# A change to a kernel

A Trainium2 kernel in raw Bass. Each change is traced through the code before it is run; then its result is given, and at the end why.

## The inputs

From the reference program:

~~~python
kernel_name = 'mk_gnn_preln_d4_gnn_r16_4f8170'
~~~

The reference program's inputs, by name, type and shape:

~~~text
x: float32 [625, 512]
src: int32 [20000]
dst: int32 [20000]
edge_attr_4: float32 [20000, 4]
edge_attr_64: float32 [20000, 64]
edge_attr_8: float32 [20000, 8]
edge_type_8: int32 [20000]
edge_weight: float32 [20000]
L0_gnn_W: float32 [512, 1024]
L0_gnn_b: float32 [512]
L1_gnn_basis0: float32 [4, 512, 512]
L1_gnn_comp0: float32 [8, 4]
L1_gnn_bias0: float32 [512]
L1_gnn_loop0: float32 [512, 512]
L1_gnn_basis1: float32 [4, 512, 512]
L1_gnn_comp1: float32 [8, 4]
L1_gnn_bias1: float32 [512]
L1_gnn_loop1: float32 [512, 512]
L2_gnn_W_up0: float32 [128, 128]
L2_gnn_W_up1: float32 [128, 128]
L2_gnn_W_mlp1: float32 [8, 64]
L2_gnn_W_mlp2: float32 [64, 64]
L2_gnn_W_mlp3: float32 [64, 64]
L2_gnn_W_mlp4: float32 [64, 512]
L2_gnn_W_out0: float32 [256, 128]
L2_gnn_W_out1: float32 [256, 128]
L3_gnn_W1: float32 [1088, 512]
L3_gnn_b1: float32 [512]
L3_gnn_W2: float32 [512, 512]
L3_gnn_b2: float32 [512]
L3_gnn_W3: float32 [1024, 512]
L3_gnn_b3: float32 [512]
L3_gnn_W4: float32 [512, 512]
L3_gnn_b4: float32 [512]
L3_gnn_gamma: float32 [512]
L3_gnn_beta: float32 [512]
~~~

## The kernel

This version passes the check below. Parts that the changes do not touch are left out, as marked.

~~~python
import numpy as np
import concourse.bass as bass
from concourse import mybir
from contextlib import ExitStack
FP32 = mybir.dt.float32
BF16 = mybir.dt.bfloat16
FP16 = mybir.dt.float16
I32 = mybir.dt.int32
U32 = mybir.dt.uint32
ALU = mybir.AluOpType
ACT = mybir.ActivationFunctionType
AX = mybir.AxisListType
P = 128
NODES, D, EDGES = 625, 512, 20000
NB, BN = 5, 125
EP = 125
# ... lines 17 to 25 left out
Y, WEIGHT = 0, 4
RELS, BASES = 8, 4
MUL, HID = 128, 64
CELL = 16
# ... lines 30 to 33 left out
PT = 2 * NI
# ... lines 35 to 37 left out
COEFS = 2 * BASES
# ... lines 39 to 41 left out
EPS = 1e-5
LIMIT = 20.0
GROWN = float(np.exp(LIMIT))
class Program:
    def __init__(self, nc, args, out):
        self.nc, self.inp, self.out = nc, args, out
        self.keep = ExitStack()
    def sb(self, name, shape, dt=FP32, ctx=None):
        return (ctx or self.keep).enter_context(self.nc.sbuf_tensor(name, shape, dt))
def constants(pg):
    nc = pg.nc
    pg.iota_free = pg.sb("iota_free", [P, P])
    pg.iota_src = pg.sb("iota_src", [P, PW], FP16)
    pg.iota_lane = pg.sb("iota_lane", [P, PT], BF16)
    pg.iota16 = pg.sb("iota16", [P, P], BF16)
    pg.lane_no = pg.sb("lane_no", [P, 1])
    pg.ident = pg.sb("ident", [P, P])
# ... lines 59 to 64 stand in the diff
    pg.dst_in_block = pg.sb("dst_in_block", [P, NT])
    pg.block_of_tile = pg.sb("block_of_tile", [P, NT])
    pg.block_of_group = pg.sb("block_of_group", [1, NG], I32)
    pg.slot_row = pg.sb("slot_row", [EP, EC], U32)
    pg.x = pg.sb("x", [BN, NB, D])
    pg.x_stats = pg.sb("x_stats", [BN, NB, 6])
    pg.h_room = pg.sb("h", [P, NB, D])
    pg.h = pg.h_room[0:BN, :, :]
    pg.hT = pg.sb("hT", [P, D // P, NODES])
    pg.sorted = nc.dram_tensor("sorted_records", [NT * P, RECORD], FP32).ap()
    pg.pair_keep, pg.pair_once = ExitStack(), ExitStack()
    pg.pairs = pg.sb("pairs", [P, NB, COEFS + 1, PW], ctx=pg.pair_keep)
    pg.edge_record = pg.sb("edge_record", [P, LANDED, RECORD], ctx=pg.pair_keep)
    pg.pair_src = pg.sb("pair_src", [P, PT], ctx=pg.pair_once)
    pg.pair_cell = pg.sb("pair_cell", [P, PT, CELL], BF16, pg.pair_once)
    pg.pair_high = pg.sb("pair_high", [P, PT, COEFS + 1], BF16, pg.pair_once)
    pg.pair_rest = pg.sb("pair_rest", [P, PT, COEFS], FP16, pg.pair_once)
    pg.pair_lane = pg.sb("pair_lane", [EP, EC], ctx=pg.pair_once)
    pg.pair_tile = pg.sb("pair_tile", [EP, EC], ctx=pg.pair_once)
    pg.key_part = pg.sb("key_part", [EP, 2, EC], ctx=pg.pair_once)
    pg.weight_part = pg.sb("weight_part", [EP, 3, EC], ctx=pg.pair_once)
    pg.late_ends = pg.sb("late_ends", [EP, EC - EARLY, 2], ctx=pg.pair_once)
    pg.column_of_item = pg.sb("column_of_item", [1, NI], I32, pg.pair_once)
    room = pg.pairs[:, :, :, :].rearrange("p s n d -> p (s n d)")
    late, rank, empty = (EC - EARLY) * RECORD, EC * BUCKETS, NT * RECORD // 5
    pg.late_record = room[0:EP, 0:late].rearrange("p (j r) -> p j r", r=RECORD)
    pg.bucket_rank = room[0:EP, late:late + rank].rearrange("p (b j) -> p b j", j=EC)
    pg.blank = room[:, late + rank:late + rank + empty]
    halves = room[0:EP, late + rank + empty:late + rank + empty + rank].bitcast(BF16)
    pg.first_in_row = halves[:, 0:rank].rearrange("p (b j) -> p b j", j=EC)
    pg.bucket_mine = halves[:, rank:2 * rank].rearrange("p (b j) -> p b j", j=EC)
    used = late + rank + empty + rank
    pg.bucket_slot = room[0:EP, used:used + rank].rearrange("p (j b) -> p j b", b=BUCKETS)
    pg.emptied = pg.keep.enter_context(nc.semaphore("emptied"))
    pg.x_in = pg.keep.enter_context(nc.semaphore("x_in"))
    pg.record_in = pg.keep.enter_context(nc.semaphore("late_record_in"))
    pg.scattered = pg.keep.enter_context(nc.semaphore("record_scattered"))
    pg.arrived = [pg.keep.enter_context(nc.semaphore(f"arrived{b}")) for b in range(RING * TG)]
    pg.landed = [0] * (RING * TG)
    with nc.semaphore("filled") as filled, nc.Block() as block:
        @block.gpsimd
        def _(pool):
# ... lines 107 to 111 left out
                           allow_small_or_imprecise_dtypes=True)
            nc.gpsimd.iota(pg.iota16[:, :], [[1, P]], base=0, channel_multiplier=0,
                           allow_small_or_imprecise_dtypes=True)
# ... lines 115 to 120 stand in the diff
            nc.gpsimd.affine_select(out=pg.ident[:, :], in_=pg.ident[:, :], compare_op=ALU.not_equal, fill=1.0,
                                    base=0, pattern=[[-1, P]], channel_multiplier=1).then_inc(filled, 1)
            pool.wait_ge(filled, 3)
            nc.gpsimd.tensor_copy(pg.ident16[:, :], pg.ident[:, :])
            nc.gpsimd.affine_select(out=pg.before[:, :], in_=pg.ones[:, :], compare_op=ALU.is_gt, fill=0.0,
                                    base=0, pattern=[[1, P]], channel_multiplier=-1)
def place_edges(pg):
    nc = pg.nc
    with ExitStack() as ctx:
        edge_values = pg.h_room[0:EP, :, :].rearrange("p b d -> p (b d)")[:, 0:14 * EC].rearrange("p (n j) -> p n j", j=EC)
        src, rel, dst, block_of, in_block, sub, low, weight, key1, slot, unit = (edge_values[:, n, :] for n in range(11))
# ... lines 132 to 164 left out
        sem = {n: ctx.enter_context(nc.semaphore(n)) for n in
               ("dst_in", "ints_in", "record_in", "blanked", "kept", "iota_done", "chain",
                "rows_counted", "rows_summed", "ints_read", "weight_read", "weight_rounded", "weight_part", "weight_left", "tables_made", "tables_turned")}
        block = ctx.enter_context(nc.Block())
        records = pg.inp["edge_floats"].rearrange("(p j) r -> p j r", j=EC)
        @block.sync
        def _(sp):
            sp.dma_start(ints[:, 1, :], pg.inp["dst"].rearrange("(p j) -> p j", j=EC)).then_inc(sem["dst_in"], 16)
            for n, name in ((0, "src"), (2, "edge_type_8")):
                sp.dma_start(ints[:, n, :], pg.inp[name].rearrange("(p j) -> p j", j=EC)).then_inc(sem["ints_in"], 16)
            sp.dma_start(pg.edge_record[0:EP, 0:EARLY, :], records[:, 0:EARLY, :]).then_inc(sem["record_in"], 16)
            sp.dma_start(late[:, :, :], records[:, EARLY:EC, :]).then_inc(sem["record_in"], 16)
            sp.wait_ge(sem["record_in"], 32)
            sp.wait_ge(sem["blanked"], 1)
            empty = pg.sorted.rearrange("t r -> (t r)").rearrange("(n p f) -> n p f", n=5, p=P)
            for n in range(5):
                sp.dma_start(empty[n, :, :], blank[:, :]).then_inc(pg.emptied, 16)
            sp.dma_start(pg.x[:, :, :], pg.inp["x"].rearrange("(b p) d -> p b d", p=BN)).then_inc(pg.x_in, 16)
            sp.wait_ge(sem["ints_in"], 32)
        @block.gpsimd
        def _(pool):
            nc.gpsimd.iota(bucket_no[:, :], [[1, BUCKETS]], base=0, channel_multiplier=0,
                           allow_small_or_imprecise_dtypes=True)
            nc.gpsimd.memset(zero[:, :], 0.0)
            nc.gpsimd.memset(unit_size[:, :], 32768.0)
            nc.gpsimd.iota(group_no[:, :], [[1, NG]], base=0, channel_multiplier=0,
                           allow_small_or_imprecise_dtypes=True).then_inc(sem["iota_done"], 1)
            for n in range(2):
                pool.wait_ge(sem["weight_part"], n + 1)
                rest = weight if n == 0 else pg.weight_part[:, 2, :]
                nc.gpsimd.tensor_tensor(pg.weight_part[:, 2, :], rest[:, :], pg.weight_part[:, n, :],
                                        ALU.subtract).then_inc(sem["weight_left"], 1)
        @block.scalar
        def _(act):
            def fill(to, value):
                parts, size = to.shape
                return nc.scalar.activation(to, pg.ones[0:parts, 0:1].broadcast_to([parts, size]), ACT.Copy,
                                            scale=float(value))
# ... lines 203 to 226 left out
        def _(pe):
            pe.wait_ge(sem["rows_counted"], 1)
            nc.tensor.matmul(row_ps[0:EP, 0:BUCKETS], pg.before[0:EP, 0:EP], in_row[:, :], start=True, stop=True)
            nc.tensor.matmul(row_ps[:, 64:64 + BUCKETS], pg.ones[0:EP, :], in_row[:, :],
                             start=True, stop=True).then_inc(sem["rows_summed"], 1)
            pe.wait_ge(sem["tables_made"], 1)
            nc.tensor.matmul(table_ps[0:1, 0:P], bucket_of[:, :], pg.ident[:, :], start=True,
                             stop=True).then_inc(sem["tables_turned"], 1)
        @block.vector
        def _(dve):
# ... lines 237 to 239 left out
                ins.then_inc(sem["chain"], 1)
                dve.wait_ge(sem["chain"], done[0])
# ... lines 242 to 325 left out
            nc.vector.scalar_tensor_tensor(out=pg.pair_tile[:, :], in0=unit[:, :], scalar=-2.0,
                                           in1=slot_i[:, :], op0=ALU.mult, op1=ALU.add)
# ... lines 328 to 337 left out
            nc.vector.tensor_reduce(bucket_of[:, :], reached[:, :], AX.X, ALU.add).then_inc(sem["tables_made"], 1)
            dve.wait_ge(sem["tables_turned"], 1)
            nc.vector.tensor_scalar(pg.column_of_item[:, :], table_ps[0:1, 0:NI], float(BUCKETS - 1), float(CELL),
# ... lines 341 to 346 stand in the diff
        key_hot = pg.sb("pair_key_hot", [EP, 4, 2, P], FP16, ctx)
        weight_hot = pg.sb("pair_weight_hot", [EP, 4, 3, P], BF16, ctx)
        comp = pg.sb("pair_comp", [P, 2, RELS * BASES], ctx=ctx)
# ... lines 350 to 352 left out
        low = room[:, (RELS + 2) * PT:(RELS + 2) * PT + PT // 2].bitcast(BF16)
        key, filled, key_i = room[:, 0:PT], room[:, PT:2 * PT], room[:, 2 * PT:3 * PT].bitcast(I32)
        part_i = room[:, 3 * PT:6 * PT].bitcast(I32).rearrange("p (n t) -> p n t", t=PT)
        room_T = pg.hT[:, :, :].rearrange("p f n -> p (f n)")
        zero = room_T[:, 0:2 * PT]
        pg.minus_src = room_T[:, PT * COEFS:PT * (COEFS + 1)]
        coef = room_T[:, 0:PT * COEFS].rearrange("p (t n) -> p t n", n=COEFS)
        slots_ps = ctx.enter_context(nc.psum_tensor("pair_slots_ps", [P, 3, 512], FP32))
        lanes_hot, keys_hot, weights_hot, free, zeroed, placed, comp_in, chain = (
# ... lines 362 to 367 stand in the diff
            for c in range(2):
                sp.dma_start(comp[:, c, :], row_on_all(pg.inp[f"L1_gnn_comp{c}"].rearrange("r b -> (r b)"), P))\
                    .then_inc(comp_in, 16)
            sp.wait_ge(comp_in, 32)
            sp.wait_ge(pg.x_in, 16)
        @block.gpsimd
        def _(pool):
            nc.gpsimd.memset(zero[:, :], 0.0).then_inc(zeroed, 1)
            pool.wait_ge(pg.emptied, 16 * 5)
            scatter_records(pg, range(0, EARLY))
# ... lines 378 to 400 left out
        def _(act):
            with act.Fori(0, EC // STRIDE) as i:
                for n in range(STRIDE):
                    s = n % 4
                    j = STRIDE * i + n
                    act.wait_ge(lanes_hot, j + 1)
                    act.wait_ge(free, j + 1)
                    for c in range(3):
# ... lines 409 to 414 stand in the diff
            for n in range(4):
                nc.scalar.activation(pairs[:, n * size:(n + 1) * size], pg.ones[:, 0:1].broadcast_to([P, size]),
                                     ACT.Copy, scale=0.0)
        @block.vector
        def _(dve):
            done = [0]
            def link(ins):
                done[0] += 1
                ins.then_inc(chain, 1)
                dve.wait_ge(chain, done[0])
            with dve.Fori(0, EC // STRIDE) as i:
                for n in range(STRIDE):
# ... lines 427 to 433 left out
                    for c in range(2):
                        last = nc.vector.tensor_scalar(key_hot[:, s, c, :], pg.iota_lane[0:EP, 0:P],
# ... lines 436 to 441 stand in the diff
                                                in1=key[:, :], op0=ALU.mult, op1=ALU.add))
            nc.vector.tensor_scalar(filled[:, :], key[:, :], 0.0, None, ALU.is_gt)
# ... lines 444 to 446 left out
            nc.vector.tensor_copy(pg.pair_high[:, :, COEFS], filled[:, :])
# ... lines 448 to 451 left out
            nc.vector.tensor_copy(low[:, :], part_i[:, 0, :])
            nc.vector.tensor_copy(rel[:, :], part_i[:, 1, :])
            nc.vector.tensor_scalar(pg.minus_src[:, :], part_i[:, 2, :], -1.0, None, ALU.mult)
# ... lines 455 to 457 left out
            nc.vector.tensor_tensor(pg.pair_cell[:, :, :],
                                    low[:, :].rearrange("p (t a) -> p t a", a=1).broadcast_to([P, PT, CELL]),
                                    pg.iota16[:, 0:CELL].rearrange("p (a d) -> p a d", a=1)
                                    .broadcast_to([P, PT, CELL]), ALU.is_equal)
            for r in range(RELS):
# ... lines 463 to 468 stand in the diff
                    at = r * BASES + n % BASES
                    c = comp[:, n // BASES, at:at + 1]
                    if r == 0:
                        last = nc.vector.tensor_scalar(coef[:, :, n], masks[:, r, :], c, None, ALU.mult)
                    else:
                        last = nc.vector.scalar_tensor_tensor(out=coef[:, :, n], in0=masks[:, r, :], scalar=c,
                                                              in1=coef[:, :, n], op0=ALU.mult, op1=ALU.add)
                link(last)
            link(nc.vector.tensor_copy(pg.pair_high[:, :, 0:COEFS], coef[:, :, :]))
            nc.vector.tensor_tensor(pg.pair_rest[:, :, :], coef[:, :, :], pg.pair_high[:, :, 0:COEFS], ALU.subtract)
# ... lines 479 to 483 left out
def build_pairs(pg):
    nc = pg.nc
    ROUND, DVE_TURN = 4, 3
    with ExitStack() as ctx:
        src_hot = pg.sb("src_hot", [P, 2, 2, PW], BF16, ctx)
        src_off = pg.sb("src_off", [P, PW], FP16, ctx)
        high = pg.sb("cell_high", [P, 2, 2, COEFS + 1, CELL], BF16, ctx)
# ... lines 491 to 497 left out
        name_chain, names_made, names_turned = (
            ctx.enter_context(nc.semaphore(f"pairs_{n}")) for n in ("name_chain", "names_made", "names_turned"))
        first_hot, off_made, second_hot, cells_made, used, added = (
            ctx.enter_context(nc.semaphore(f"pairs_{n}"))
            for n in ("first_hot", "off_made", "second_hot", "cells_made", "used", "added"))
        block = ctx.enter_context(nc.Block())
        @block.sync
        def _(sp):
            sp.wait_ge(pg.scattered, 16 * EARLY)
            sp.dma_start(pg.edge_record[0:EP, 0:EC - EARLY, :],
                         pg.inp["edge_floats"].rearrange("(p j) r -> p j r", j=EC)[:, EARLY:EC, :])\
                .then_inc(pg.record_in, 16)
        @block.tensor
        def _(pe):
# ... lines 512 to 516 left out
            def products(g, h, turn, second):
                pe.wait_ge(cells_made, g + 1)
                pe.wait_ge(added, g + 1)
# ... lines 520 to 539 left out
        def _(pool):
            with pool.Fori(0, NI // 2) as i:
                for h in range(2):
                    g = 2 * i + h
                    t = g * 2
                    pool.wait_ge(used, g + 1)
                    cells = pg.pair_cell[:, bass.ds(t, 2), :].rearrange("p t (a d) -> p t a d", a=1)
                    for to, of in ((high, pg.pair_high), (rest, pg.pair_rest)):
                        n = of.shape[2]
                        last = nc.gpsimd.tensor_tensor(to[:, h, :, :, :], cells.broadcast_to([P, 2, n, CELL]),
                                                       of[:, bass.ds(t, 2), :].rearrange("p t (n a) -> p t n a", a=1)
                                                       .broadcast_to([P, 2, n, CELL]), ALU.mult)
                    last.then_inc(cells_made, 1)
        @block.scalar
        def _(act):
            act.sem_inc(second_hot, 1)
            act.wait_ge(names_turned, 1)
            def operand(g, h, second):
                act.wait_ge(second_hot, second)
                nc.scalar.activation(src_off[:, :], pg.iota_src[:, :], ACT.Abs,
                                     bias=pg.minus_src[:, bass.ds(2 * g + 1, 1)]).then_inc(off_made, 1)
                act.wait_ge(off_made, second)
                act.wait_ge(used, g + 1)
                nc.scalar.activation(src_hot[:, h, 1, :], src_off[:, :], ACT.Relu, bias=pg.ones[:, 0:1],
                                     scale=-1.0).then_inc(second_hot, 1)
            with act.Fori(0, (NI - 2) // ROUND) as i:
                for turn in range(DVE_TURN):
# ... lines 567 to 572 stand in the diff
        @block.vector
        def _(dve):
            def operand(g, h, turn):
                dve.wait_ge(used, g + 1)
                for k in range(2 if turn == DVE_TURN else 1):
# ... lines 578 to 580 left out
            def add(g, h):
# ... lines 582 to 584 left out
                dve.wait_ge(added, g + 2)
                into = pg.pairs[:, :, :, bass.ds(at, CELL)]
                nc.vector.tensor_tensor(into, into, ps[h][:, 0:NB, 0:(COEFS + 1) * CELL]
                                        .rearrange("p s (n d) -> p s n d", d=CELL), ALU.add).then_inc(added, 1)
            dve.sem_inc(added, 2)
# ... lines 590 to 609 left out
def gather_sems(pg, ctx, tag, ring=2):
    nc = pg.nc
    sems = {n: ctx.enter_context(nc.semaphore(f"{tag}_{n}")) for n in ("idx_copied", "gather_free", "passed")}
    sems["arrived"] = pg.arrived
    sems["before"] = list(pg.landed)
# ... lines 615 to 617 left out
def normalize(pg, tag, columns=None, sp_work=None, pool_work=None, pe_work=None, halves=False, room=None, stats=None):
    nc = pg.nc
    with ExitStack() as ctx:
# ... lines 621 to 628 left out
        chain, var, root, scaled, normed, turned, high_made, taken = (
            ctx.enter_context(nc.semaphore(f"{tag}_{n}"))
            for n in ("chain", "var", "root", "scaled", "normed", "turned", "high_made", "taken"))
        block = ctx.enter_context(nc.Block())
        @block.vector
        def _(dve):
            if given:
                dve.sem_inc(chain, 1)
            else:
                for b in range(NB):
                    last = nc.vector.bn_stats(out=stats[:, b, :], in_=pg.x[:, b, :])
                last.then_inc(chain, 1)
            dve.wait_ge(chain, 1)
            for b in range(NB):
                last = nc.vector.bn_aggr(out=mv[:, b, :], in_=stats[:, b, :])
            last.then_inc(chain, 1)
            dve.wait_ge(chain, 2)
            nc.vector.tensor_scalar(sd[:, :], mv[:, :, 1], EPS, None, ALU.add).then_inc(var, 1)
            dve.wait_ge(root, 1)
            nc.vector.reciprocal(rs[:, :], sd[:, :]).then_inc(chain, 1)
            dve.wait_ge(chain, 3)
            nc.vector.scalar_tensor_tensor(out=nmr[:, :], in0=mv[:, :, 0], scalar=-1.0, in1=rs[:, :],
                                           op0=ALU.mult, op1=ALU.mult).then_inc(scaled, 1)
            if not halves:
                for b in range(NB):
                    dve.wait_ge(turned, b + 1)
# ... lines 655 to 663 left out
        def _(act):
            if room is not None:
                conv_weight_high(pg, room, act, 0)
            act.wait_ge(var, 1)
            nc.scalar.sqrt(sd[:, :], sd[:, :]).then_inc(root, 1)
            act.wait_ge(scaled, 1)
            for b in range(NB):
                nc.scalar.activation(pg.h[:, b, :], pg.x[:, b, :], ACT.Relu, bias=nmr[:, b:b + 1],
                                     scale=rs[:, b:b + 1]).then_inc(normed, 1)
            if halves:
                for b in range(NB):
                    act.wait_ge(turned, b + 1)
                    nc.scalar.copy(hT_parts(pg)[:, 0, :, nodes_of(b)], ps[b % 2][:, :, 0:BN]).then_inc(high_made, 1)
        @block.sync
        def _(sp):
            if sp_work is not None:
                sp_work(sp)
            if room is not None:
                for c in range(CONVS):
                    sp.dma_start(room.bias[:, c, :], row_on_all(pg.inp[f"L1_gnn_bias{c}"], BN)).then_inc(room.bias_in, 16)
        @block.gpsimd
        def _(pool):
            if pool_work is not None:
                pool_work(pool)
        @block.tensor
        def _(pe):
            if pe_work is not None:
                pe_work(pe)
            for b in range(NB):
                pe.wait_ge(normed, b + 1)
                if b >= 2:
                    pe.wait_ge(taken, b - 1)
                for f in range(D // P):
                    of = pg.h[:, b, f * P:(f + 1) * P] if columns is None else columns(b, f)
                    last = nc.tensor.transpose(ps[b % 2][:, f, 0:BN], of, pg.ident[0:BN, 0:BN])
                last.then_inc(turned, 1)
def row_on_all(row, partitions):
    return row.rearrange("(a n) -> a n", a=1).broadcast_to([partitions, row.shape[0]])
def weight_rows(w):
    return w.rearrange("(f p) n -> p f n", p=P)
def accumulate(nc, out, pairs):
    for n, (lhsT, rhs) in enumerate(pairs):
        last = nc.tensor.matmul(out, lhsT, rhs, start=(n == 0), stop=(n == len(pairs) - 1))
    return last
def nodes_of(b):
    return slice(b * BN, (b + 1) * BN)
def pair_columns(pg, sb, n, b):
    return pg.pairs[0:BN, sb, n, b * P:(b + 1) * P]
CONVS = 2
UT = 2 * TG
class ConvLoad:
    def __init__(self, pg, ctx):
        self.full = pg.sb("conv_w", [P, 4, D], ctx=ctx)
        self.w_in, self.w_split = (ctx.enter_context(pg.nc.semaphore(f"conv_{n}")) for n in ("w_in", "w_split"))
class ConvRoom:
    def __init__(self, pg, ctx, load):
        nc = pg.nc
        self.full, self.w_in, self.w_split = load.full, load.w_in, load.w_split
# ... lines 722 to 724 left out
        self.bias = pg.sb("conv_bias", [BN, CONVS, D], ctx=ctx)
        self.w_high, self.w_read, self.bias_in = (
            ctx.enter_context(nc.semaphore(f"conv_{n}")) for n in ("w_high", "w_read", "bias_in"))
def load_conv_weight(pg, room, sp, m):
    c, k = divmod(m, BASES + 1)
    src = pg.inp[f"L1_gnn_loop{c}"] if k == 0 else pg.inp[f"L1_gnn_basis{c}"][k - 1, :, :]
    if m >= 1:
        sp.wait_ge(room.w_split, m)
    sp.dma_start(room.full[:, :, :], weight_rows(src)).then_inc(room.w_in, 16)
def conv_weight_high(pg, room, act, m):
    act.wait_ge(room.w_in, 16 * (m + 1))
    if m >= 2:
        act.wait_ge(room.w_read, m - 1)
    pg.nc.scalar.copy(room.parts[:, m % 2, 0, :, :], room.full[:, :, :]).then_inc(room.w_high, 1)
def conv_weight_low(pg, room, dve, m):
    dve.wait_ge(room.w_high, m + 1)
    pg.nc.vector.tensor_tensor(room.parts[:, m % 2, 1, :, :], room.full[:, :, :], room.parts[:, m % 2, 0, :, :],
                               ALU.subtract).then_inc(room.w_split, 1)
def three_products(high_a, low_a, high_b, low_b):
    return [(high_a, high_b), (high_a, low_b), (low_a, high_b)]
def pair_high(pg, n):
    return pg.pairs[0:BN, :, n, :].bitcast(BF16)[..., 1::2]
def pair_low(pg, n):
    return pg.pairs[0:BN, :, n, :].bitcast(BF16)[..., 0::2]
def split_pairs(pg, n):
    return pg.nc.vector.tensor_tensor(pair_low(pg, n), pg.pairs[0:BN, :, n, :], pair_high(pg, n), ALU.subtract)
def hT_parts(pg):
    return pg.hT[:, :, :].rearrange("p f n -> p (f n)").bitcast(BF16).rearrange("p (a f n) -> p a f n", a=2, f=4)
def layer0(pg, conv, stats):
    nc = pg.nc
    with ExitStack() as ctx:
        w = pg.sb("w0", [P, 8, D], ctx=ctx)
        bias = pg.sb("bias0", [BN, D], ctx=ctx)
        total = pg.sb("total0", [BN, D], ctx=ctx)
        totalT = pg.sb("total0T", [P, 2, 4, BN], BF16, ctx)
# ... lines 760 to 799 stand in the diff
                        pe.wait_ge(low, b + 1)
                    for m, (lhsT, rhs) in enumerate(three_products(high_a, low_a, w_high[:, f, :], w_low[:, f, :])):
# ... lines 802 to 808 stand in the diff
                pe.wait_ge(scaled, b + 1)
                if b >= 2:
                    pe.wait_ge(low, b - 1)
                for f in range(4):
                    last = nc.tensor.transpose(turn_ps[b % 2][:, f, 0:BN], total[:, f * P:(f + 1) * P],
                                               pg.ident[0:BN, 0:BN])
                last.then_inc(turned, 1)
                product(b)
# ... lines 817 to 828 stand in the diff
        @block.vector
        def _(dve):
            done = [0]
            def link(ins):
                done[0] += 1
                ins.then_inc(chain, 1)
# ... lines 835 to 841 stand in the diff
                if b >= 1:
                    dve.wait_ge(turned, b)
                nc.vector.tensor_scalar(total[:, :], mean_ps[b % 2][0:BN, :], share[:, b:b + 1], None,
                                        ALU.mult).then_inc(scaled, 1)
            def total_low(b):
                dve.wait_ge(high, b + 1)
                nc.vector.tensor_tensor(totalT[:, 1, :, :], turn_ps[b % 2][:, :, 0:BN],
                                        totalT[:, 0, :, :], ALU.subtract).then_inc(low, 1)
            def add(b):
                dve.wait_ge(out_made, b + 1)
                dve.wait_ge(biased, b + 1)
# ... lines 853 to 863 stand in the diff
                if b + 1 < NB:
                    scale(b + 1)
                if b >= 1:
# ... lines 867 to 870 left out
def relation_conv(pg, c, room, stats):
# ... lines 872 to 878 left out
    with ExitStack() as ctx:
        mixed, bias, hT = room.mixed, room.bias[:, c, :], hT_parts(pg)
        out_ps = [ctx.enter_context(nc.psum_tensor(f"rc{c}_out{b}", [P, D], FP32)) for b in range(NB)]
        mix_ps = [ctx.enter_context(nc.psum_tensor(f"rc{c}_mix{n}", [P, D], FP32)) for n in range(2)]
        mix_made, mix_high, mix_taken, mix_read, out_made, chain, h_made, turned_h, h_high, h_taken = (
            ctx.enter_context(nc.semaphore(f"rc{c}_{n}")) for n in
            ("mix_made", "mix_high", "mix_taken", "mix_read", "out_made", "chain", "h_made", "turned_h", "h_high",
             "h_taken"))
        if c == 1:
# ... lines 888 to 895 left out
            halves = h_room[:, size:size + UT * P].bitcast(BF16)
            parts = halves[:, 0:UT * P].rearrange("p (t n a) -> p t n a", t=UT, n=2)
            turned = halves[:, UT * P:2 * UT * P]
# ... lines 899 to 901 left out
            high_made, low_made, turned_made, turned_taken, stored, chunk_read, small_made, small_taken, small_stored = (
                ctx.enter_context(nc.semaphore(f"attr_{n}")) for n in (
                    "high_made", "low_made", "turned_made", "turned_taken", "stored", "chunk_read", "small_made", "small_taken",
                    "small_stored"))
            landed = [ctx.enter_context(nc.semaphore(f"attr_landed{n}")) for n in range(2)]
        block = ctx.enter_context(nc.Block())
# ... lines 908 to 915 left out
        def _(sp):
            def land(n):
# ... lines 918 to 921 left out
                sp.dma_start(landing[:, at:at + chunk(n).stop - chunk(n).start, :], rows[:, chunk(n), :])\
                    .then_inc(landed[n % 2], 16)
# ... lines 924 to 926 left out
            else:
# ... lines 928 to 932 left out
                for u in range(UNITS):
                    sp.wait_ge(turned_taken, u + 1)
                    sp.dma_start(pg.attr_parts[2 * u:2 * u + 2, :, :].rearrange("g r e -> r g e"),
                                 turned[:, :].rearrange("p (g e) -> p g e", g=2)).then_inc(stored, 16)
# ... lines 937 to 947 left out
        def _(pool):
            if c == 0:
                pool.wait_ge(pg.record_in, 16)
                scatter_records(pg, range(EARLY, EC))
        @block.tensor
        def _(pe):
# ... lines 954 to 967 left out
            def turn(u):
                pe.wait_ge(low_made, u + 1)
                if u >= 1:
                    pe.wait_ge(turned_taken, u)
                for t in range(UT):
                    last = nc.tensor.transpose(halves_ps[:, t * P:(t + 1) * P],
                                               parts[:, t, :, :].rearrange("p n a -> p (n a)"), pg.ident16[:, :])
                last.then_inc(turned_made, 1)
# ... lines 976 to 982 left out
            for k in range(BASES):
                high, low = pair_high(pg, c * BASES + k), pair_low(pg, c * BASES + k)
# ... lines 985 to 1124 left out
def layers_0_and_1(pg):
    with ExitStack() as ctx:
        conv = ConvLoad(pg, ctx)
# ... lines 1128 to 1144 left out
def message_pass(pg, tag, tableU, total, room, later):
# ... lines 1146 to 1149 left out
    with ExitStack() as ctx:
# ... lines 1151 to 1172 left out
        block = ctx.enter_context(nc.Block())
# ... lines 1174 to 1222 left out
        def _(pe):
# ... lines 1224 to 1230 left out
            def path_weights(g, h, k):
# ... lines 1232 to 1234 left out
                high, low = upper(hid3[:, h, cols]), hid3_low[:, h, cols]
# ... lines 1236 to 1267 left out
        def _(act):
            def layer(g, h, n):
                act.wait_ge(layer_made, 3 * g + n + 1 + 6)
                scale = 1.0 / np.sqrt(8.0) if n == 0 else SILU_2MOM / np.sqrt(float(HID))
                to = (hid[0][:, :], hid[1][:, :], hid3[:, h, :])[n]
                nc.scalar.activation(to, mlp_ps[:, 0:HALF], ACT.Silu, scale=float(scale)).then_inc(layer_done, 1)
            def vector_paths(g, h, k):
                t = g * TG + k
                act.wait_ge(t2_ready, t + 1)
                for m in range(3):
                    last = nc.scalar.activation(msg[:, k, (2 + m) * MUL:(3 + m) * MUL], t2[:, k % 2, :], ACT.Copy,
                                                scale=pg.record[:, bass.ds(t, 1), Y + 1 + m])
# ... lines 1280 to 1360 left out
def edge_mlp_pass(pg, table_src, by_dst, w_attr, w_attr_rest, w2, later, gathers, total):
# ... lines 1362 to 1367 left out
    with ExitStack() as ctx:
# ... lines 1369 to 1387 left out
        block = ctx.enter_context(nc.Block())
# ... lines 1389 to 1443 left out
        def _(pe):
# ... lines 1445 to 1468 left out
            def second_layer(n, g, r, u, i):
# ... lines 1470 to 1473 left out
                pairs = []
                for f in range(4):
                    high, low = upper(first[:, r % 2, f, tile]), first_low[:, r % 2, f, tile]
# ... lines 1477 to 1503 left out
        def _(act):
# ... lines 1505 to 1512 left out
            def square1(n, u):
                act.wait_ge(clamped1, n + 1)
                nc.scalar.activation(act1[:, u, :, :], act1[:, u, :, :], ACT.Square,
                                     bias=pg.ones[:, 0:1]).then_inc(act1_chain, 1)
            def square2(n, u):
                act.wait_ge(clamped2, n + 1)
                nc.scalar.activation(act2[:, u, :, :], act2[:, u, :, :], ACT.Square,
                                     bias=pg.ones[:, 0:1]).then_inc(act2_chain, 1)
            def log1(n, u):
                act.wait_ge(act1_chain, 2 * n + 1)
                nc.scalar.activation(act1[:, u, :, :], act1[:, u, :, :], ACT.Ln,
                                     bias=pg.ones[:, 0:1]).then_inc(act1_chain, 1)
            def log2(n, u):
                act.wait_ge(act2_chain, 2 * n + 1)
                nc.scalar.activation(act2[:, u, :, :], act2[:, u, :, :], ACT.Ln,
                                     bias=pg.ones[:, 0:1]).then_inc(act2_chain, 1)
# ... lines 1529 to 1661 left out
    def load(self, pg, sp):
        sp.wait_ge(self.zeroed, 4)
        for to, src in ((self.w1, "W_mlp1"), (self.w2, "W_mlp2"), (self.w3, "W_mlp3")):
            rows = pg.inp[f"L2_gnn_{src}"].shape[0]
            for n in range(2):
                sp.dma_start(to[n * rows:(n + 1) * rows, n * HID:(n + 1) * HID],
                             pg.inp[f"L2_gnn_{src}"]).then_inc(self.loaded, 16)
        for n in range(2):
            sp.dma_start(self.w4[n * HID:(n + 1) * HID, n, :], pg.inp["L2_gnn_W_mlp4"]).then_inc(self.loaded, 16)
# ... lines 1671 to 1699 left out
def up_rows(pg, room, table):
    nc = pg.nc
    with ExitStack() as ctx:
# ... lines 1703 to 1705 left out
        w_in, made, taken = (ctx.enter_context(nc.semaphore(f"up_{n}")) for n in ("w_in", "made", "taken"))
# ... lines 1707 to 1710 left out
        def load(sp):
            for n in range(2):
                sp.dma_start(w_up[:, n, :], pg.inp[f"L2_gnn_W_up{n}"]).then_inc(w_in, 16)
            room.load(pg, sp)
        normalize(pg, "n2", stats=pg.x_stats, columns=irreps, sp_work=load, pool_work=lambda pool: room.clear(pg, pool))
        block = ctx.enter_context(nc.Block())
        @block.tensor
        def _(pe):
            pe.wait_ge(w_in, 32)
            for b in range(NB):
                if b >= 2:
                    pe.wait_ge(taken, b - 1)
                for f in range(4):
                    last = nc.tensor.matmul(ps[b % 2][0:BN, f * MUL:(f + 1) * MUL], pg.hT[:, f, nodes_of(b)],
                                            w_up[:, min(f, 1), :], start=True, stop=True)
                last.then_inc(made, 1)
        @block.vector
        def _(dve):
            for b in range(NB):
                dve.wait_ge(made, b + 1)
                nc.vector.tensor_copy(rows[:, b, :], ps[b % 2][0:BN, :]).then_inc(taken, 1)
        @block.sync
        def _(sp):
            for b in range(NB):
                sp.wait_ge(taken, b + 1)
                sp.dma_start(table[nodes_of(b), :], rows[:, b, :]).then_inc(room.table_stored, 16)
            sp.wait_ge(room.table_stored, 16 * NB)
def out_rows(pg, later, total):
    nc = pg.nc
    scale = SILU_2MOM / np.sqrt(float(HID)) / np.sqrt(float(MUL)) / np.sqrt(2.0 * MUL) / 10.0
# ... lines 1741 to 1744 left out
        out_ps = [ctx.enter_context(nc.psum_tensor(f"out_ps{n}", [P, D], FP32)) for n in range(2)]
        inner_ps = [ctx.enter_context(nc.psum_tensor(f"inner_ps{n}", [P, D], FP32)) for n in range(2)]
        turned, first_taken, second_taken, made, read, chain = (
            ctx.enter_context(nc.semaphore(f"out_{n}"))
            for n in ("turned", "first_taken", "second_taken", "made", "read", "chain"))
        block = ctx.enter_context(nc.Block())
        @block.tensor
        def _(pe):
            def turn(b):
                if b >= 2:
                    pe.wait_ge(first_taken, b - 1)
                    pe.wait_ge(second_taken, b - 1)
                for f in range(8):
                    last = nc.tensor.transpose(turn_ps[b % 2][f // 4][:, f % 4, 0:BN],
                                               total[:, b, f * P:(f + 1) * P], pg.ident[0:BN, 0:BN])
                last.then_inc(turned, 1)
# ... lines 1761 to 1776 left out
        def _(act):
            for b in range(NB):
                act.wait_ge(turned, b + 1)
                if b >= 2:
                    act.wait_ge(made, b - 1)
                nc.scalar.copy(totalT[:, b % 2, 0:4, :], turn_ps[b % 2][0][:, :, 0:BN]).then_inc(first_taken, 1)
# ... lines 1783 to 1847 left out
    pg.dst_row = nc.dram_tensor("dst_row", [NG, SG], BF16).ap()
# ... lines 1849 to 1860 left out
        block = ctx.enter_context(nc.Block())
# ... lines 1862 to 1877 left out
        def _(act):
            nc.scalar.copy(w_attr[:, :], later.attr[:, :]).then_inc(w_high, 1)
            for b in range(NB):
                if b < 4:
                    nc.scalar.copy(w2[:, 0, b, :], later.big[:, 2, b, :]).then_inc(w_high, 1)
                act.wait_ge(src_made, b + 1)
                nc.scalar.copy(rows[:, b, 0, :], src_ps[b % 2][0:BN, :]).then_inc(src_high, 1)
            for b in range(NB):
                act.wait_ge(to_taken, b + 1)
                nc.scalar.copy(by_dst[:, b, 0, :], x_dst[:, b, :]).then_inc(to_high, 1)
        @block.gpsimd
        def _(pool):
            nc.gpsimd.memset(w_attr_rest[HID:P, :], 0.0).then_inc(cleared, 1)
            pool.wait_ge(cleared, 1)
            nc.gpsimd.memset(total[:, :, :], 0.0).then_inc(cleared, 1)
            pool.wait_ge(cleared, 2)
            pool.wait_ge(table_stored, 16 * NB)
            for g in range(2):
                gathers.rows(pg, pool, g, g)
                for k in range(TG):
                    gathers.gather(pg, table, g, k)
# ... lines 1899 to 1955 left out
        out_ps = [ctx.enter_context(nc.psum_tensor(f"tail_out{n}", [P, D], FP32)) for n in range(2)]
# ... lines 1957 to 1964 left out
        block = ctx.enter_context(nc.Block())
        @block.tensor
        def _(pe):
            def turn(b):
                if b >= 2:
                    pe.wait_ge(taken, b - 1)
                for f in range(4):
                    last = nc.tensor.transpose(turn_ps[b % 2][:, f, 0:BN], total[:, b, f * P:(f + 1) * P],
                                               pg.ident[0:BN, 0:BN])
                last.then_inc(turned, 1)
# ... lines 1975 to 2008 left out
        def _(pool):
            for b in range(NB):
                nc.gpsimd.tensor_tensor(pg.h[:, b, :], pg.h[:, b, :], b4, ALU.add).then_inc(h_ready, 1)
            for b in range(NB):
                nc.gpsimd.tensor_tensor(pg.x[:, b, :], pg.x[:, b, :], beta, ALU.add).then_inc(x_ready, 1)
# ... lines 2014 to 2100 left out
        def _(sp):
            for b in range(NB):
                sp.wait_ge(final, b + 1)
                sp.dma_start(pg.out[nodes_of(b), :], pg.x[:, b, :]).then_inc(stored, 16)
            sp.wait_ge(stored, 16 * NB)
# ... lines 2106 to 2128 left out
    pg = Program(nc, args, out)
# ... lines 2130 to 2151 left out
~~~

## The check

Each version is built for the chip and then run in the instruction-level simulator with its race detector on. The run must end, and the outputs must be finite and agree with the reference within bounds. A version can fail by a data race, a semaphore race, a deadlock, NaN or inf, wrong values, a read of memory that it has not written, or a refusal by the build. The simulator fills memory that was never written with NaN and refuses most reads of bytes that still belong to an earlier tile.

## Change 1, to the kernel above

~~~diff
--- before.py
+++ after.py
@@ -59,6 +59,7 @@
     pg.ones = pg.sb("ones", [P, P])
     pg.ident16 = pg.sb("ident16", [P, P], BF16)
     pg.before = pg.sb("before", [P, P])
+    pg.ones16 = pg.sb("ones16", [P, 1], BF16)
     pg.ln2 = pg.sb("ln2", [P, 1])
     pg.record = pg.sb("slot_record", [P, NT, 4])
     pg.src_row = pg.sb("src_row", [P, NT], U32)
@@ -115,6 +116,7 @@
             nc.gpsimd.iota(pg.lane_no[:, :], [[1, 1]], base=0, channel_multiplier=1,
                            allow_small_or_imprecise_dtypes=True)
             nc.gpsimd.memset(pg.ln2[:, :], float(np.log(2.0)))
+            nc.gpsimd.memset(pg.ones16[:, :], 1.0)
             nc.gpsimd.memset(pg.ident[:, :], 0.0).then_inc(filled, 1)
             nc.gpsimd.memset(pg.ones[:, :], 1.0).then_inc(filled, 1)
             pool.wait_ge(filled, 2)
@@ -341,6 +343,10 @@
                                     ALU.min, ALU.mult)
 def order_pairs(pg):
     nc = pg.nc
+    x_mv = pg.sb("x_mv", [BN, NB, 2], ctx=pg.pair_once)
+    x_sd = pg.sb("x_sd", [BN, NB], ctx=pg.pair_once)
+    pg.x_rs = pg.sb("x_rs", [BN, NB], ctx=pg.pair_once)
+    pg.x_nmr = pg.sb("x_nmr", [BN, NB], ctx=pg.pair_once)
     with ExitStack() as ctx:
         lane_hot = pg.sb("pair_lane_hot", [EP, 4, P], BF16, ctx)
         tile_hot = pg.sb("pair_tile_hot", [EP, 4, PT], BF16, ctx)
@@ -362,6 +368,7 @@
             ctx.enter_context(nc.semaphore(n)) for n in (
                 "pair_lanes_hot", "pair_keys_hot", "pair_weights_hot", "pair_hot_free", "pair_zeroed", "pair_placed",
                 "pair_comp_in", "pair_chain"))
+        x_chain, x_var, x_root = (ctx.enter_context(nc.semaphore(f"x_{n}")) for n in ("chain", "var", "root"))
         block = ctx.enter_context(nc.Block())
         @block.sync
         def _(sp):
@@ -409,6 +416,8 @@
                         last = nc.scalar.activation(weight_hot[:, s, c, :], lane_hot[:, s, :], ACT.Copy,
                                                     scale=pg.weight_part[:, c, bass.ds(j, 1)])
                     last.then_inc(weights_hot, 1)
+            act.wait_ge(x_var, 1)
+            nc.scalar.sqrt(x_sd[:, :], x_sd[:, :]).then_inc(x_root, 1)
             act.wait_ge(pg.emptied, 16 * 5)
             pairs = pg.pairs[:, :, :, :].rearrange("p s n d -> p (s n d)")
             size = pairs.shape[1] // 4
@@ -436,6 +445,16 @@
                                                        pg.pair_lane[:, bass.ds(j, 1)], pg.key_part[:, c, bass.ds(j, 1)],
                                                        ALU.is_equal, ALU.mult)
                     last.then_inc(keys_hot, 1)
+            dve.wait_ge(pg.x_in, 16)
+            for b in range(NB):
+                last = nc.vector.bn_stats(out=pg.x_stats[:, b, :], in_=pg.x[:, b, :])
+            last.then_inc(x_chain, 1)
+            dve.wait_ge(x_chain, 1)
+            for b in range(NB):
+                last = nc.vector.bn_aggr(out=x_mv[:, b, :], in_=pg.x_stats[:, b, :])
+            last.then_inc(x_chain, 1)
+            dve.wait_ge(x_chain, 2)
+            nc.vector.tensor_scalar(x_sd[:, :], x_mv[:, :, 1], EPS, None, ALU.add).then_inc(x_var, 1)
             dve.wait_ge(placed, 1)
             link(nc.vector.tensor_copy(key[:, :], slots_ps[:, 0, PT:2 * PT]))
             link(nc.vector.scalar_tensor_tensor(out=key[:, :], in0=slots_ps[:, 0, 0:PT], scalar=1024.0,
@@ -463,6 +482,11 @@
                 last = nc.vector.scalar_tensor_tensor(out=masks[:, r, :], in0=rel[:, :], scalar=float(r),
                                                       in1=weight[:, :], op0=ALU.is_equal, op1=ALU.mult)
             link(last)
+            dve.wait_ge(x_root, 1)
+            nc.vector.reciprocal(pg.x_rs[:, :], x_sd[:, :]).then_inc(x_chain, 1)
+            dve.wait_ge(x_chain, 3)
+            nc.vector.scalar_tensor_tensor(out=pg.x_nmr[:, :], in0=x_mv[:, :, 0], scalar=-1.0, in1=pg.x_rs[:, :],
+                                           op0=ALU.mult, op1=ALU.mult)
             dve.wait_ge(comp_in, 32)
             for r in range(RELS):
                 for n in range(COEFS):
@@ -567,6 +591,9 @@
                     operand(ROUND * i + turn, turn % 2, DVE_TURN * i + turn + 1)
             for turn in range(2):
                 operand(NI - 2 + turn, turn, DVE_TURN * (NI - 2) // ROUND + turn + 1)
+            for b in range(NB):
+                nc.scalar.activation(pg.h[:, b, :], pg.x[:, b, :], ACT.Relu, bias=pg.x_nmr[:, b:b + 1],
+                                     scale=pg.x_rs[:, b:b + 1])
             act.wait_ge(pg.record_in, 16)
             for n, column in enumerate((SRC, DST)):
                 nc.scalar.copy(pg.edge_record[0:EP, 0:EC - EARLY, column], pg.late_ends[:, :, n])
@@ -760,40 +787,61 @@
         count = pg.sb("count0", [BN, NB], ctx=ctx)
         share = pg.sb("share0", [BN, NB], ctx=ctx)
         count_ps = ctx.enter_context(nc.psum_tensor("count_ps", [P, D], FP32))
-        w_in, bias_in, counted, made, scaled, turned, high, low, out_made, added, biased, split, chain = (
+        bias_in, counted, made, scaled, turned, high, low, out_made, added, biased, split, chain = (
             ctx.enter_context(nc.semaphore(f"first_{n}")) for n in (
-                "w_in", "bias_in", "counted", "made", "scaled", "turned", "high", "low", "out_made", "added", "biased",
+                "bias_in", "counted", "made", "scaled", "turned", "high", "low", "out_made", "added", "biased",
                 "split", "chain"))
-        def load(sp):
-            for n in range(2):
-                sp.dma_start(w[:, 4 * n:4 * n + 4, :], weight_rows(pg.inp["L0_gnn_W"][n * D:(n + 1) * D, :]))\
-                    .then_inc(w_in, 16)
-            sp.dma_start(bias[:, :], row_on_all(pg.inp["L0_gnn_b"], BN)).then_inc(bias_in, 16)
-            load_conv_weight(pg, conv, sp, 0)
-        def counts(pe):
-            for b in range(NB):
-                accumulate(nc, count_ps[:, b:b + 1], [(pair_columns(pg, sb, COEFS, b), pg.ones[0:BN, 0:1])
-                                                      for sb in range(NB)]).then_inc(counted, 1)
-        normalize(pg, "n0", sp_work=load, pe_work=counts, halves=True)
+        w_in, counts_early, counts_late, h_low, h_turned, h_high, h_taken = (
+            ctx.enter_context(nc.semaphore(f"first_{n}")) for n in (
+                "w_in", "counts_early", "counts_late", "h_low", "h_turned", "h_high", "h_taken"))
+        w_rest_in = ctx.enter_context(nc.semaphore("first_w_rest_in"))
+        h_words = pg.h[:, :, :].bitcast(BF16)
+        h_parts = h_words[..., 1::2], h_words[..., 0::2]
+        linked = pair_high(pg, COEFS), pair_low(pg, COEFS)
+        EARLY_SETS = 3
         mean_ps = [ctx.enter_context(nc.psum_tensor(f"mean_ps{n}", [P, D], FP32)) for n in range(2)]
         turn_ps = [ctx.enter_context(nc.psum_tensor(f"mean_turn{n}", [P, 4, P], FP32)) for n in range(2)]
         out_ps = [ctx.enter_context(nc.psum_tensor(f"first_out{n}", [P, D], FP32)) for n in range(2)]
         hT, words = hT_parts(pg), w[:, :, :].bitcast(BF16)
         w_high, w_low = words[..., 1::2], words[..., 0::2]
+        h_ps = [out_ps[n][:, :].bitcast(BF16).rearrange("p (a f n) -> p a f n", a=2, f=4) for n in range(2)]
         block = ctx.enter_context(nc.Block())
+        @block.sync
+        def _(sp):
+            for n, landed in ((0, w_in), (1, w_rest_in)):
+                sp.dma_start(w[:, 4 * n:4 * n + 4, :], weight_rows(pg.inp["L0_gnn_W"][n * D:(n + 1) * D, :]))\
+                    .then_inc(landed, 16)
+            sp.dma_start(bias[:, :], row_on_all(pg.inp["L0_gnn_b"], BN)).then_inc(bias_in, 16)
+            load_conv_weight(pg, conv, sp, 0)
         @block.tensor
         def _(pe):
+            def linked_columns(a, sb, b):
+                return linked[a][:, sb, b * P:(b + 1) * P]
             def mean(b):
                 if b >= 2:
                     pe.wait_ge(scaled, b - 1)
-                accumulate(nc, mean_ps[b % 2][:, :], [(pair_columns(pg, sb, COEFS, b), pg.h[:, sb, :])
-                                                      for sb in range(NB)]).then_inc(made, 1)
+                accumulate(nc, mean_ps[b % 2][:, :], [
+                    pair for sb in range(NB) for pair in three_products(
+                        linked_columns(0, sb, b), linked_columns(1, sb, b), h_parts[0][:, sb, :], h_parts[1][:, sb, :])])\
+                    .then_inc(made, 1)
+            def turn(b):
+                if b >= 2:
+                    pe.wait_ge(h_high, b - 1)
+                    pe.wait_ge(h_taken, b - 1)
+                for a in range(2):
+                    for f in range(4):
+                        last = nc.tensor.transpose(h_ps[b % 2][:, a, f, 0:BN], h_parts[a][:, b, f * P:(f + 1) * P],
+                                                   pg.ident16[0:BN, 0:BN])
+                last.then_inc(h_turned, 1)
             def product(b):
                 if b >= 2:
                     pe.wait_ge(added, b - 1)
                 parts = [(hT[:, 0, f, nodes_of(b)], hT[:, 1, f, nodes_of(b)], f) for f in range(4)]
                 parts += [(totalT[:, 0, f, :], totalT[:, 1, f, :], 4 + f) for f in range(4)]
                 for n, (high_a, low_a, f) in enumerate(parts):
+                    if b == 0 and n == 0:
+                        pe.wait_ge(h_high, NB)
+                        pe.wait_ge(h_taken, NB)
                     if b == 0:
                         pe.wait_ge(split, n // 4 + 1)
                     if n == 4:
@@ -802,7 +850,15 @@
                         last = nc.tensor.matmul(out_ps[b % 2][0:BN, :], lhsT, rhs, start=(n == 0 and m == 0),
                                                 stop=(n == 7 and m == 2))
                 last.then_inc(out_made, 1)
+            pe.wait_ge(counts_early, 1)
+            pe.wait_ge(counts_late, 1)
+            for b in range(NB):
+                accumulate(nc, count_ps[:, b:b + 1], [(linked_columns(a, sb, b), pg.ones16[0:BN, :])
+                                                      for sb in range(NB) for a in range(2)]).then_inc(counted, 1)
+            pe.wait_ge(h_low, 1)
             mean(0)
+            for b in range(NB):
+                turn(b)
             for b in range(NB):
                 if b + 1 < NB:
                     mean(b + 1)
@@ -817,12 +873,18 @@
         @block.scalar
         def _(act):
             for b in range(NB):
+                act.wait_ge(h_turned, b + 1)
+                nc.scalar.copy(hT[:, 0, :, nodes_of(b)], h_ps[b % 2][:, 0, :, 0:BN]).then_inc(h_high, 1)
+            for b in range(NB):
                 act.wait_ge(turned, b + 1)
                 if b >= 1:
                     act.wait_ge(out_made, b)
                 nc.scalar.copy(totalT[:, 0, :, :], turn_ps[b % 2][:, :, 0:BN]).then_inc(high, 1)
         @block.gpsimd
         def _(pool):
+            at = slice(EARLY_SETS, NB)
+            nc.gpsimd.tensor_tensor(linked[1][:, at, :], pg.pairs[0:BN, at, COEFS, :], linked[0][:, at, :],
+                                    ALU.subtract).then_inc(counts_late, 1)
             pool.wait_ge(bias_in, 16)
             for b in range(NB):
                 nc.gpsimd.tensor_tensor(pg.x[:, b, :], pg.x[:, b, :], bias[:, :], ALU.add).then_inc(biased, 1)
@@ -835,7 +897,7 @@
                 dve.wait_ge(chain, done[0])
             def split_weight(n):
                 at = slice(4 * n, 4 * n + 4)
-                dve.wait_ge(w_in, 16 * 2)
+                dve.wait_ge(w_in if n == 0 else w_rest_in, 16)
                 nc.vector.tensor_tensor(w_low[:, at, :], w[:, at, :], w_high[:, at, :], ALU.subtract).then_inc(split, 1)
             def scale(b):
                 dve.wait_ge(made, b + 1)
@@ -853,11 +915,20 @@
                 nc.vector.tensor_tensor(pg.x[:, b, :], pg.x[:, b, :], out_ps[b % 2][0:BN, :], ALU.add).then_inc(added, 1)
                 dve.wait_ge(added, b + 1)
                 nc.vector.bn_stats(out=stats[:, b, :], in_=pg.x[:, b, :])
+            def h_turned_low(b):
+                dve.wait_ge(h_turned, b + 1)
+                nc.vector.tensor_copy(hT[:, 1, :, nodes_of(b)], h_ps[b % 2][:, 1, :, 0:BN]).then_inc(h_taken, 1)
+            at = slice(0, EARLY_SETS)
+            nc.vector.tensor_tensor(linked[1][:, at, :], pg.pairs[0:BN, at, COEFS, :], linked[0][:, at, :],
+                                    ALU.subtract).then_inc(counts_early, 1)
+            nc.vector.tensor_tensor(h_parts[1][:, :, :], pg.h[:, :, :], h_parts[0][:, :, :], ALU.subtract).then_inc(h_low, 1)
             dve.wait_ge(counted, NB)
             link(nc.vector.tensor_scalar(count[:, :], count_ps[0:BN, 0:NB], 1.0, None, ALU.max))
             link(nc.vector.reciprocal(share[:, :], count[:, :]))
             split_weight(0)
             scale(0)
+            for b in range(NB):
+                h_turned_low(b)
             split_weight(1)
             for b in range(NB):
                 total_low(b)
~~~

### Trace

1. The hunks in order:
   - A new `ones16` [P,1] BF16 is set by the Pool engine.
   - `x_mv`, `x_sd`, `x_rs`, `x_nmr` are allocated in `pair_once`, with semaphores `x_chain`, `x_var`, `x_root`.
   - `order_pairs`: the scalar engine takes the square root of `x_sd`. The vector engine runs bn_stats, bn_aggr and the add, then the reciprocal and `x_nmr`.
   - `build_pairs`: the scalar engine writes `pg.h`.
   - `layer0`: `normalize("n0")` goes. Pairs and `h` become bf16 halves in place, and `h` is transposed through `h_ps`, a BF16 view of `out_ps`. New semaphores are `counts_early`, `counts_late`, `h_low`, `h_turned`, `h_high`, `h_taken`, and `w_rest_in` splits the weight wait.

2. Is `ones16` written before its reader? Its memset sits in the constants block on the Pool queue, and the reader is the tensor engine in `layer0`, several blocks later. It is [P,1], and the reader takes `[0:BN, :]`. Nothing there fails.

3. Statistics in `order_pairs`. `dve.wait_ge(pg.x_in, 16)` matches the one x DMA. Five bn_stats end in `x_chain` 1, which is awaited; five bn_aggr end in 2, awaited; the add gives `x_var` 1. The scalar engine waits for it, writes `x_sd` in place and gives `x_root` 1. The vector engine waits for that, and the reciprocal brings `x_chain` to 3, which is awaited before `x_nmr`. Each value comes from one incrementing engine in order.
   Can the two engines wait in a ring? The scalar engine leaves its loop after `weights_hot`, then needs `x_var`, which the vector engine issues after its own loop and before `placed`. `x_root` depends only on `x_var`, so there is no ring.

4. Writing `pg.h` in `build_pairs`: `bias=pg.x_nmr[:, b:b + 1]` and `scale=pg.x_rs[:, b:b + 1]` were finished in the preceding block. The `pair_once` buffers are live, since this same block reads `pg.late_ends` and `pg.pair_cell`. `pg.x` was loaded earlier and is changed only in `layer0`. Lines 491 to 497 are left out, so another use of `h_room` in this block cannot be examined.

5. The removed `normalize("n0")` took with it the production of `h` and `hT`, the counts and the DMA issue. The new `@block.sync` issues the two weight DMAs with separate semaphores, and `split_weight(n)` waits 16 on the matching one. `bias_in` and the conv load remain. `product(0)` waits `split` 1 at n=0..3 and 2 at n=4..7, so each weight half is split before use.

6. In-place halves. `h_parts[1]` overwrites the low two bytes of each fp32 word while the same instruction reads that word and its high half. The addresses coincide element by element, the form `split_pairs` already has. `linked[1]` is divided: sets 0..2 on the vector engine (`counts_early`), sets 3..4 on Pool (`counts_late`). The ranges are disjoint, and the tensor engine waits for both before counting, then for `h_low` before `mean(0)` and the transposes. All are SBUF operands, so the ban on PSUM operands does not touch the Pool use.

7. PSUM space and shapes. `count_ps` 1 + `mean_ps` 2 + `turn_ps` 2 + `out_ps` 2 = 7 banks of 8. `h_ps[n]` is 2 x 4 x 128 bf16 = 2048 bytes, exactly one bank. Each transpose writes 125 columns, an odd run. The Trainium skill's PSUM page says a last 2-byte slot is paired with zero; that zero falls in column 125, which the copies `0:BN` skip. Each run starts at a multiple of 256 bytes. The odd count is harmless.

8. Tensor engine order: counts, `mean(0)`, `turn(0)`, `turn(1)`. `turn(2)` waits `h_high` 1 and `h_taken` 1, and `turn(4)` waits 3 and 3. `h_taken` comes after `scale(0)`, which needs `made` 1 from `mean(0)`, already issued. `product(0)` waits 5 and 5 before writing `out_ps[0]`. No cycle arises, and tensor writes never meet the readers of the same bank.

9. Are the two readers of an `h_ps` bank ordered against each other? The scalar engine has `act.wait_ge(h_turned, b + 1)` and then copies `h_ps[b % 2][:, 0, :, 0:BN]`. The vector engine has `dve.wait_ge(h_turned, b + 1)` and then copies `h_ps[b % 2][:, 1, :, 0:BN]`.
   - For b=0 both read bank `out_ps[0]`: the first 1024 bytes and the second 1024 bytes of the same 2 KiB, on all 128 partitions. Both are released by `h_turned` 1.
   - For b=2 `turn(2)` waits for both copies of b=0, so both engines are again released together by `h_turned` 3 on the same bank. For b=4 it is `h_turned` 5.
   - Neither engine waits on the other's `h_high` or `h_taken` before reading; only the tensor engine waits on those.
   The PSUM page says a scalar read with a vector read of one bank and quadrant collides, even on disjoint columns, and returns mostly wrong data. The contrast is in `total_low`: `dve.wait_ge(high, b + 1)` orders the vector read of `turn_ps` behind the scalar copy. In `out_rows` the scalar copy reads `turn_ps[b % 2][0]`, a bank of its own. No line closes the new pair.

10. Overlap is likely. Each copy covers 4 x 125 elements per partition; for b=2 and b=4 both queues are normally already waiting when the last transpose lands.

11. `totalT`, `hT` and `total`: `h_high` and `h_taken` both at 5 precede the first `hT` read, and the halves of `hT` are written by different engines at different addresses. `scale(0)` fills `total` before the vector transposed copies, and its reader waits `scaled`. These close.

12. Ranking: the semaphore counts, bounds and space hold. The one open fault is the unordered scalar and vector reads of one PSUM bank in the `h_ps` evacuation. It recurs on five blocks, and the forecast is a bank conflict; the remaining doubt is whether the detector counts two reads as one.

Verdict before the run: it fails with a data race (chance of passing: 36 in 100).

### Result

The version failed with a data race.

~~~text
PsumBankConflict: PSUM bank conflict (core 0): Activation READ(first_out0) and the earlier DVE READ(first_out0) both use PSUM bank 5, partitions 0-31, and nothing orders them: the earlier instruction is DVE instruction #1093 and engine Activation is only synchronized with DVE instructions through #1088.
Prior Instruction I-2768 : DVE TensorCopy wait:S[first_h_turned]>=1 out=[dt.bfloat16@hT_set+2500:[[5000, 128], [625, 4], [1, 125]]] in=[dt.bfloat16@first_out0_set+512:[[1024, 128], [128, 4], [1, 125]]]  update:S[first_h_taken]++1
Current Instruction I-2722 : ACT TensorCopy wait:S[first_h_turned]>=1 out=[dt.bfloat16@hT_set:[[5000, 128], [625, 4], [1, 125]]] in=[dt.bfloat16@first_out0_set:[[1024, 128], [128, 4], [1, 125]]]  update:S[first_h_high]++1
~~~

## Trying a fix

Step 9 found it. Bank 5 is `first_out0`, partitions 0-31: DVE #1093 (I-2768, `h_taken`) and Activation's I-2722 (`h_high`) both wait only `first_h_turned` 1, and Activation is synchronized with DVE only through #1088. The vector copy must follow the scalar copy.

~~~diff
--- before.py
+++ after.py
@@ -917,5 +917,5 @@
                 nc.vector.bn_stats(out=stats[:, b, :], in_=pg.x[:, b, :])
             def h_turned_low(b):
-                dve.wait_ge(h_turned, b + 1)
+                dve.wait_ge(h_high, b + 1)
                 nc.vector.tensor_copy(hT[:, 1, :, nodes_of(b)], h_ps[b % 2][:, 1, :, 0:BN]).then_inc(h_taken, 1)
             at = slice(0, EARLY_SETS)
~~~

`h_high` at b + 1 follows the scalar copy of block b, which itself waits for `h_turned`, so the transposes and the first read are both covered. For b + 2, `turn` already waits for `h_taken`. The scalar copies need only `h_turned`, so no ring forms, and no count or space changes. The remaining risk is a fault hidden until now, such as the early `pg.h` writes or wrong values; it seems modest. Chance of passing: 85 in 100.

The patched version passed the check.

The run confirms that ordering the vector read behind the scalar copy clears the check, and that the early writes of `pg.h` and the new counts hide no second fault from it. The patched version was not run on a chip. The patch cures the fault; it gives up the overlap of the two copies within one block. The try's "The vector copy must follow the scalar copy" is too strong: the two reads need an order, and the scalar copy placed behind the vector copy would satisfy the rule as well. The code printed shows no second place to mend.

## Why change 1 failed

The rule that decides the case is in the Trainium skill's page on PSUM: accesses by two engines to one bank and quadrant must be ordered, reads against reads included. A chip would be harmed where the two reads overlap in time: the page measured such reads colliding, on disjoint columns too, with status 1004 and wrong data. Before the change these copies did not exist in `layer0`; `normalize` with `halves=True` filled `hT`, its vector side likely in the left-out lines.

The trace in hindsight. Step 9 decided it, with `total_low` as the ordered contrast. Step 12's doubt, "whether the detector counts two reads as one", is settled: it reports two unordered reads of one bank. Step 8's "tensor writes never meet the readers of the same bank" holds for `h_ps` by the `h_high` and `h_taken` waits. Step 4 left lines 491 to 497 unexamined; the patched version keeps that scalar write of `pg.h` and passed. Step 4's "is changed only in `layer0`" is false as worded: a block printed near the end also adds `beta` into `pg.x`, but the step only needs `pg.x` unchanged up to `build_pairs`, so the forecast does not rest on it.

To carry over. When a change lets two engines access one PSUM tile, as when its evacuation is split between the scalar and the vector engine, compute the bytes and partitions of both accesses. If they share a 2 KiB bank in a common 32-partition quadrant, look for waits, direct or through a third engine, that put one access after the other's completion. A shared wait on the producer does not order two readers against each other.
